# A change to a kernel

A Trainium2 kernel in raw Bass. Each change is traced through the code before it is run; then its result is given, and at the end why.

## The inputs

From the reference program:

~~~python
kernel_name = 'mk_adj_preln_d2_adj_r2_a67a7a'
_drawn_inputs = setup_inputs
def setup_inputs(seed: int=0):
    np.random.seed(seed)
    _w = jnp.asarray
    def _rec_inputs():
        import jax
        import jax.numpy as jnp
        _gk = jax.random.key(seed)
        x = -0.0005207 + 1.001 * jax.random.normal(jax.random.fold_in(_gk, 1), (4096, 128), jnp.float32)
        _a = jax.random.bernoulli(jax.random.fold_in(_gk, 2), 0.00390625, (4096, 4096))
        adj = _a.astype(jnp.int32)
        return (x, adj)
    x, adj = _rec_inputs()
    def _L0_gnn_setup():
        import jax, jax.numpy as jnp
        import numpy as np
        NEG_INF = -9000000000000000.0
        key = jax.random.key(seed)
        k1, k2, k3, k4 = jax.random.split(key, 4)
        N, F_IN, F_OUT = (4096, 128, 128)
        x = jax.random.normal(k1, (N, F_IN), dtype=jnp.float32)
        adj = jax.random.randint(k2, (N, N), 0, 2, dtype=jnp.int32)
        W = jax.random.normal(k3, (F_OUT, F_IN), dtype=jnp.float32) * (1.0 / np.sqrt(F_IN))
        a = jax.random.normal(k4, (2 * F_OUT,), dtype=jnp.float32) * (1.0 / np.sqrt(2 * F_OUT))
        return {'x': x, 'adj': adj, 'W': W, 'a': a}
    _L0_gnn_all = _L0_gnn_setup()
    _L0_gnn_in = {k: v for k, v in _L0_gnn_all.items() if k in ('W', 'a')}
    del _L0_gnn_all
    def _L1_gnn_setup():
        import jax, jax.numpy as jnp
        import numpy as np
        N = 4096
        IN_FEATS = 128
        OUT_FEATS = 128
        key = jax.random.key(seed)
        k_adj, k_x, k_att, k_w = jax.random.split(key, 4)
        adjacency = jax.random.randint(k_adj, (N, N), 0, 2, dtype=jnp.int32)
        inputs = jax.random.normal(k_x, (N, IN_FEATS), dtype=jnp.float32)
        attention_projection = jax.random.normal(k_att, (N, N), dtype=jnp.float32)
        W = jax.random.normal(k_w, (IN_FEATS, OUT_FEATS), dtype=jnp.float32) / np.sqrt(IN_FEATS)
        b = jnp.zeros((OUT_FEATS,), dtype=jnp.float32)
        return {'adjacency': adjacency, 'inputs': inputs, 'attention_projection': attention_projection, 'W': W, 'b': b}
    _L1_gnn_all = _L1_gnn_setup()
    _L1_gnn_in = {k: v for k, v in _L1_gnn_all.items() if k in ('W', 'b')}
    del _L1_gnn_all
    return {'x': x, 'adj': adj, 'L0_gnn_W': _L0_gnn_in['W'], 'L0_gnn_a': _L0_gnn_in['a'], 'L1_gnn_W': _L1_gnn_in['W'], 'L1_gnn_b': _L1_gnn_in['b']}
def setup_inputs(seed=0):
    import zlib
    import numpy as np
    out = dict(_drawn_inputs(seed))
    spreads = {'L1_gnn_b': (0.0, 0.553)}
    factors = {}
    for name, (base, spread) in spreads.items():
        noise = np.random.default_rng([zlib.crc32(name.encode()), seed]).standard_normal(out[name].shape)
        drawn = base * np.exp(spread * noise) if base else spread * noise
        out[name] = jnp.asarray(drawn.astype(out[name].dtype))
    for name, factor in factors.items():
        out[name] = (out[name] * factor).astype(out[name].dtype)
    return out
~~~

## The kernel

This version passes the check below. Parts that the changes do not touch are left out, as marked.

~~~python
from contextlib import ExitStack
import concourse.bass as bass
from concourse import mybir
ALU = mybir.AluOpType
ACT = mybir.ActivationFunctionType
F32 = mybir.dt.float32
F16 = mybir.dt.float16
F8 = mybir.dt.float8e4
U8 = mybir.dt.uint8
U32 = mybir.dt.uint32
I32 = mybir.dt.int32
AX_X = mybir.AxisListType.X
P = 128
N = 4096
F = 128
NJ = N // P
IG = 512
NG = N // IG
NB = IG // P
CJ = 4
NCH = NJ // CJ
# ... lines 22 to 24 left out
KEEP = NG // 2
SLOTS = KEEP + 1
MERGED = NG - 1 - KEEP
# ... lines 28 to 30 left out
ORDER = [KEEP - 1, NG - 1] + [g for m in range(MERGED) for g in (KEEP + m, m)]
ROUNDS = [(g, 0, NB) for g in ORDER[:-1]] + [(ORDER[-1], b, NB // 2) for b in (0, NB // 2)]
SC = 4096.0
EPS = 1e-5
W = F + 1
# ... lines 36 to 50 stand in the diff
    eng.wait_ge(sem, level)
    eng.reg_add(level, level, step)
def gat_sum_kernel(nc, x_in, adj_in, w0_in, w0t_in, a_in, w1_in, b1_in, out, s_dram):
    with ExitStack() as ctx:
        def sb(name, shape, dt):
            return ctx.enter_context(nc.sbuf_tensor(name, shape, dt))
        def ps(name):
            return ctx.enter_context(nc.psum_tensor(name, [P, 512], F32))
        def sem(name):
            return ctx.enter_context(nc.semaphore(name))
        M = sb("M", [P, SLOTS * NJ * IG], U8)
# ... lines 62 to 65 left out
        s_row = sb("s_row", [P, N], F32)
        s_now = sb("s_now", [P, IG], F32)
        XAB = sb("XAB", [P, 2 * NJ * 2 * W], F16)
        XA = XAB[:, 0:NJ * 2 * W].rearrange("p (j k w) -> p j k w", k=2, w=W)
        XB = XAB[:, NJ * 2 * W:].rearrange("p (j k w) -> p j k w", k=2, w=W)
        h2 = sb("h2", [P, NJ * 2 * F], F16)
        x = sb("x", [P, NJ * F], F32)
        ident = sb("ident", [P, P], F32)
# ... lines 74 to 79 left out
        wa = sb("wa", [P, 2 * F + 2], F32)
        st = sb("st", [P, NJ * 6], F32)
        mv = sb("mv", [P, NJ * 2], F32)
        ve = sb("ve", [P, NJ], F32)
        rs = sb("rs", [P, NJ], F32)
# ... lines 85 to 93 stand in the diff
        bsj = sb("bsj", [P, NJ], F32)
        et = sb("et", [P, 3 * NJ], F32)
        Fs = sb("Fs", [P, 2 * NJ], F32)
        Gs = sb("Gs", [P, 2 * NJ], F32)
        Es = sb("Es", [P, 2 * NJ], F32)
# ... lines 99 to 108 left out
        tt = sb("tt", [P, NB * F], F32)
        hc = M[:, (SLOTS - 1) * NJ * IG:SLOTS * NJ * IG].bitcast(F32)
        work = M[:, (SLOTS - 2) * NJ * IG:(SLOTS - 1) * NJ * IG].bitcast(F32)
# ... lines 112 to 117 left out
        aux = [ps(f"aux{b}") for b in range(4)]
# ... lines 119 to 132 left out
        wa_summed = sem("wa_summed")
        wa_made = sem("wa_made")
# ... lines 135 to 137 left out
        hc_made = sem("hc_made")
        ht_turned = sem("ht_turned")
        ht_by_act = sem("ht_by_act")
        ht_by_dve = sem("ht_by_dve")
        cols_summed = sem("cols_summed")
        x_devs = sem("x_devs")
        scores_made = sem("scores_made")
        si_made = sem("si_made")
# ... lines 146 to 153 stand in the diff
        less_max = sem("less_max")
        f_made = sem("f_made")
# ... lines 156 to 161 stand in the diff
        hn4_made = sem("hn4_made")
# ... lines 163 to 169 stand in the diff
        pool_epi = sem("pool_epi")
        devs_made = sem("devs_made")
        act_scaled = sem("act_scaled")
        act_high = sem("act_high")
        row_made = sem("row_made")
# ... lines 175 to 178 left out
        xab_made = sem("xab_made")
# ... lines 180 to 195 left out
        EPI = 3
# ... lines 197 to 200 left out
        def apart_of(m):
            w = NJ * IG
            return XAB[:, :].bitcast(U8)[:, m * w:(m + 1) * w] if m < 2 else s_row[:, :].bitcast(U8)
        block = ctx.enter_context(nc.Block())
        @block.sync
        def _(sp):
            for q in range(XQ):
                w = QB * F
                sp.dma_start(x[:, q * w:(q + 1) * w], x_in[:, q * w:(q + 1) * w]).then_inc(x_here[q], 16)
            def load(g, h):
                b = h % RAW
                sp.dma_start(raw[:, b * HJ * IG:(b + 1) * HJ * IG],
                             adj_in[ds(g * P, P), h * HJ * IG:(h + 1) * HJ * IG]).then_inc(raw_here[b], 16)
            for h in range(RAW):
                load(0, h)
# ... lines 216 to 235 stand in the diff
                    load(g, h)
            for r, (g, b0, nb) in enumerate(ROUNDS):
                sp.wait_ge(o_made, blocks_before(r + 1))
                cols = slice(g * IG + b0 * F, g * IG + (b0 + nb) * F)
                sp.dma_start(out[:, cols], x[:, cols]).then_inc(stored, 16)
            sp.wait_ge(stored, 16 * len(ROUNDS))
        @block.gpsimd
        def _(pool):
# ... lines 244 to 246 left out
            p.memset(lone[:, F:W], float(N)).then_inc(consts, 1)
            p.memset(ident[:, :], 0.0).then_inc(consts, 1)
            pool.wait_ge(consts, 4)
            p.affine_select(out=ident[:, :], in_=ident[:, :], compare_op=ALU.not_equal, fill=1.0,
                            base=0, pattern=[[-1, P]], channel_multiplier=1).then_inc(ident_made, 1)
            def x_deviations(q):
                r = slice(q * QB, (q + 1) * QB)
                pool.wait_ge(x_stats, q + 1)
                p.tensor_scalar(ve[:, r], mv3[:, r, 1], EPS, 1.0, ALU.add, ALU.mult).then_inc(pool_pro, 1)
                pool.wait_ge(pool_pro, q + 1)
                p.tensor_tensor(rs[:, r], ve[:, r], half[:, :], ALU.pow).then_inc(x_devs, 1)
            def four(t, c):
                return t[:, c * IG:(c + 1) * IG].rearrange("p (b f) -> p b f", f=F)
            def spread(t, o):
                return t[:, o:o + NB].unsqueeze(2).to_broadcast([P, NB, F])
            def sum_hn(c):
                pool.wait_ge(hc_made, c + 1)
                if c == 0:
                    p.tensor_tensor(four(hsum, 0), four(hc, 0), spread(rs, 0), ALU.mult).then_inc(hsum_made, 1)
                    return
                pool.wait_ge(hsum_made, c)
                p.tensor_tensor(four(hn4, 0), four(hc, c), spread(rs, c * NB), ALU.mult).then_inc(hn4_made, 1)
                pool.wait_ge(hn4_made, c)
                p.tensor_tensor(hsum, hsum, hn4, ALU.add).then_inc(hsum_made, 1)
            def scaled_f(m):
                c, k = divmod(m, 2)
                if m >= HF:
# ... lines 274 to 297 stand in the diff
                pool.wait_ge(mask_made, (g * NCH + c + 1) * 2)
                p.tensor_tensor(own, own, new, ALU.add).then_inc(merged, 1)
            def deviations(g):
                pool.wait_ge(var_made, g + 1)
                p.tensor_scalar(gve[:, :], gmv3[:, :, 1], EPS, 1.0, ALU.add, ALU.mult).then_inc(pool_epi, 1)
# ... lines 303 to 311 stand in the diff
                for c in range(NCH):
                    merge(g, c)
                    if c == NCH // 2 - 1:
                        deviations(g - 1)
            deviations(NG - 2)
            deviations(NG - 1)
        @block.scalar
        def _(act):
# ... lines 320 to 327 stand in the diff
                    ins = a(hc[:, j * F:(j + 1) * F], x[:, j * F:(j + 1) * F], ACT.Relu, bias=nm[:, j:j + 1])
# ... lines 329 to 337 stand in the diff
                act.wait_ge(act_keys, g * NCH)
                a(s_now[:, :], s_row[:, ds(g * IG, IG)], ACT.Copy).then_inc(row_now, 1)
            def keys_free(g, c, t):
                if c == 0:
                    act.wait_ge(row_now, g + 1)
                if not (isinstance(t, int) and t < 2):
                    act.wait_ge(neg_made, t - 1)
            def keys(c, n=KACT):
                o = (c % 2) * CH
                for k in range(n):
                    j = c * CJ + k
                    last = a(key[:, o + k * IG:o + (k + 1) * IG].bitcast(F8), s_now[:, :], ACT.Relu,
                             bias=bsj[:, j:j + 1], scale=BIG, saturate=False)
                last.then_inc(act_keys, 1)
            def mask(g, h, late=False):
                b = h % RAW
                act.wait_ge(raw_here[b], 16 * (g * (2 * NCH // RAW) + h // RAW + 1))
                a(M[:, ds(slot(g, late) + h * HJ * IG, HJ * IG)],
                  raw[:, b * HJ * IG:(b + 1) * HJ * IG],
                  ACT.Copy, scale=float(TWO if late else ONE)).then_inc(mask_made, 1)
# ... lines 358 to 360 left out
            def high_part(g, b):
                act.wait_ge(block_summed, g * (NCH * NB) + ((NCH - 1) * NB + b + 1))
                a(u[:, b * W:(b + 1) * W], acc[b][:, 0:W], ACT.Copy,
                  scale=Es[:, ds(g * NB + b, 1)]).then_inc(u_high, 1)
            def turned(g):
                act.wait_ge(u_turned, g + 1)
                a(uT[:, :], aux[2][:, :], ACT.Copy).then_inc(ut_here, 1)
            def centred(g):
                act.wait_ge(devs_made, 2 * g + 2)
                for b in range(NB):
                    last = a(tt[:, b * F:(b + 1) * F], x[:, ds(g * IG + b * F, F)], ACT.Relu,
                             bias=gnm[:, b:b + 1], scale=SC)
                last.then_inc(act_scaled, 1)
                act.wait_ge(act_scaled, g + 1)
                for b in range(NB):
# ... lines 376 to 381 stand in the diff
                    act.wait_ge(hf_first, 1)
                else:
                    act.wait_ge(hf_made, m)
                a((XA, XB)[k][:, c * NB:(c + 1) * NB, 0, 0:F],
                  hf[:, (m % HF) * IG:(m % HF + 1) * IG].rearrange("p (b f) -> p b f", f=F),
                  ACT.Copy).then_inc(xab_high, 1)
            act.wait_ge(row_summed, 1)
            a(s_row[:, 0:IG], aux[0][:, :], ACT.Copy).then_inc(row_made, 1)
            a(s_now[:, :], aux[0][:, :], ACT.Copy).then_inc(row_now, 1)
            masks(0, 0)
# ... lines 392 to 401 stand in the diff
            for c in range(NCH - 1):
# ... lines 403 to 421 stand in the diff
            def next_group(g, late=False, reused=False):
                row_for_keys(g)
                if reused:
                    slot_free(g, 0)
                keys_free(g, 0, g * NCH)
                masks(g, 0, late)
                keys(0)
            def group(g, late=False, reused=False):
                if reused:
                    slot_free(g, 1)
                keys_free(g, 1, g * NCH + 1)
                mask(g, 2, late)
                high_part(g - 1, 0)
                mask(g, 3, late)
                high_part(g - 1, 1)
                high_part(g - 1, 2)
                high_part(g - 1, 3)
                keys(1)
                for c in range(2, NCH):
                    if reused:
                        slot_free(g, c)
                    keys_free(g, c, g * NCH + c)
                    masks(g, c, late)
                    keys(c)
                    if c == 4:
# ... lines 447 to 465 stand in the diff
            centred(NG - 1)
            for r, (g, _, nb) in enumerate(ROUNDS):
                act.wait_ge(agg_summed, r + 1)
                if r >= 1:
                    act.wait_ge(y_made, r)
                one = 2.0 if g >= KEEP else 1.0
                a(uT[:, 0:nb * P], aux[r % 4][:, 0:nb * P], ACT.Copy, scale=1.0 / (one * SC)).then_inc(agg_here, 1)
        @block.vector
# ... lines 474 to 482 stand in the diff
                ins.then_inc(dve_pro, 1)
            def settle():
                dve.wait_ge(dve_pro, n[0])
            dve.wait_ge(a_here, 16)
            for k in range(2):
                v.tensor_copy(uT[:, k * F:(k + 1) * F], a2[:, k:k + 1].to_broadcast([P, F])).then_inc(a_spread, 1)
            def statistics(q):
                r = slice(q * QB, (q + 1) * QB)
                dve.wait_ge(x_here[q], 16)
                for j in range(q * QB, (q + 1) * QB):
                    last = v.bn_stats(st[:, j * 6:(j + 1) * 6], x[:, j * F:(j + 1) * F])
                last.then_inc(stats_made, 1)
                dve.wait_ge(stats_made, q + 1)
                for j in range(q * QB, (q + 1) * QB):
                    last = v.bn_aggr(mv[:, 2 * j:2 * j + 2], st[:, j * 6:(j + 1) * 6])
# ... lines 498 to 513 stand in the diff
                v.tensor_copy(hT[:, g * IG:(g + 1) * IG], acc[g][:, :]).then_inc(ht_by_dve, 1)
            cols = aux[1][:, 0:2 * NT * NB].rearrange("p (j k) -> p j k", k=2)
            sj = s_cols[:, NJ:2 * NJ]
            early = NT * NB
# ... lines 518 to 547 stand in the diff
                    j = c * CJ + k
                    last = v.tensor_scalar(key[:, o + k * IG:o + (k + 1) * IG], s_row[:, ds(g * IG, IG)],
                                           nsj[:, j:j + 1], float(KEY), ALU.is_gt, ALU.mult)
                last.then_inc(keys_made, 1)
            def low_of_f(m):
                c, k = divmod(m, 2)
                X = (XA, XB)[k]
                dve.wait_ge(xab_high, m + 1)
                v.tensor_tensor(X[:, c * NB:(c + 1) * NB, 1, 0:F],
                                hf[:, (m % HF) * IG:(m % HF + 1) * IG].rearrange("p (b f) -> p b f", f=F),
                                X[:, c * NB:(c + 1) * NB, 0, 0:F], ALU.subtract).then_inc(xab_made, 1)
            def split_pos(g, c, t, late=False):
                o = (c % 2) * CH
                m = M[:, ds(slot(g, late) + c * CH, CH)].bitcast(U32)
# ... lines 562 to 577 left out
            def gather(g, blocks):
                for b in blocks:
                    ub = u[:, b * W:(b + 1) * W]
                    dve.wait_ge(u_high, g * NB + b + 1)
                    v.scalar_tensor_tensor(ub, acc[b][:, W:2 * W], Es[:, ds(g * NB + b, 1)], ub,
                                           ALU.mult, ALU.add).then_inc(u_low, 1)
                for b in blocks:
                    ub = u[:, b * W:(b + 1) * W]
                    dve.wait_ge(u_low, g * NB + b + 1)
                    v.scalar_tensor_tensor(ub, acc[b][:, 2 * W:3 * W], Es[:, ds(g * NB + (NJ + b), 1)], ub,
                                           ALU.mult, ALU.add).then_inc(u_made, 1)
            def complete(g):
# ... lines 590 to 592 left out
                dve.wait_ge(dve_epi, g * EPI + 1)
# ... lines 594 to 599 left out
            def residual(g):
                dve.wait_ge(att_made, g + 1)
                dve.wait_ge(dve_epi, g * EPI + 2)
# ... lines 603 to 609 left out
                else:
                    wait_next(dve, x1_made, x1_due, 1)
# ... lines 612 to 614 left out
                if isinstance(g, int):
                    dve.wait_ge(dve_epi, g * EPI + 3)
                else:
                    wait_next(dve, dve_epi, stats_due, EPI)
# ... lines 619 to 621 left out
            def low_normal(g):
                dve.wait_ge(act_high, g + 1)
                for b in range(NB):
                    last = v.scalar_tensor_tensor(h2[:, ds(g * 2 * IG + (2 * b + 1) * F, F)],
                                                  tt[:, b * F:(b + 1) * F], grs[:, b:b + 1],
                                                  h2[:, ds(g * 2 * IG + 2 * b * F, F)],
                                                  ALU.mult, ALU.subtract)
# ... lines 629 to 635 stand in the diff
            v.tensor_scalar(et[:, 0:NJ], sj, S[:, 0:1], None, ALU.subtract).then_inc(less_max, 1)
            dve.wait_ge(rsc_made, 1)
            dve.wait_ge(f_made, 2)
            v.tensor_tensor(Gs[:, :].rearrange("p (k j) -> p k j", k=2), Fs[:, :].rearrange("p (k j) -> p k j", k=2),
                            rsc[:, :].unsqueeze(1).to_broadcast([P, 2, NJ]), ALU.mult).then_inc(g_made, 1)
            dve.wait_ge(g_made, 1)
            v.tensor_tensor(hf[:, 0:IG].rearrange("p (b f) -> p b f", f=F),
# ... lines 643 to 683 stand in the diff
            def group(g, late=False):
                t = g * NCH
                keys(g, 1, t + 1)
                split(g, 0, t, late)
                gather(g - 1, [0])
                gather(g - 1, [1])
                gather(g - 1, [2, 3])
                split(g, 1, t + 1, late)
                complete(g - 1)
                for c in range(2, NCH):
                    keys(g, c, t + c)
                    if c == NCH - 1 and not (isinstance(g, int) and g == NG - 1):
                        keys(g + 1, 0, t + NCH)
                    split(g, c, t + c, late)
                    if c == 4:
# ... lines 699 to 710 stand in the diff
            gather(NG - 1, [0])
            gather(NG - 1, [1, 2])
            gather(NG - 1, [3])
            complete(NG - 1)
            residual(NG - 1)
            low_normal(NG - 1)
            dve.wait_ge(block_summed, NG * NCH * NB)
            dve.wait_ge(merged, MERGED * NCH)
# ... lines 719 to 725 left out
            for r, (g, b0, nb) in enumerate(ROUNDS):
# ... lines 727 to 730 left out
                for b in range(nb):
                    v.tensor_tensor(tt[:, b * F:(b + 1) * F], acc[r % 2][:, b * F:(b + 1) * F], b1[:, :],
                                    ALU.add).then_inc(y_used, 1)
                for b in range(nb):
                    dve.wait_ge(y_used, before + b + 1)
                    xb = x[:, g * IG + (b0 + b) * F:g * IG + (b0 + b + 1) * F]
                    v.scalar_tensor_tensor(xb, tt[:, b * F:(b + 1) * F], 0.0, xb, ALU.max,
                                           ALU.add).then_inc(o_made, 1)
        @block.tensor
        def _(pe):
            mm = nc.tensor.matmul
# ... lines 742 to 750 left out
            for k in range(2):
                last = mm(aux[3][:, k * F:(k + 1) * F], uT[:, k * F:(k + 1) * F], w0[:, :], start=True, stop=True,
                          skip_group_check=True)
            mm(aux[3][:, 2 * F:2 * F + 2], w0[:, :], a2[:, :], start=True, stop=True,
               skip_group_check=True).then_inc(wa_summed, 1)
            def turn_x(g):
                pe.wait_ge(hc_made, g + 1)
                for b in range(NB):
                    j = g * NB + b
                    last = nc.tensor.transpose(acc[g][:, b * P:(b + 1) * P], hc[:, j * F:(j + 1) * F], ident[:, :])
                last.then_inc(ht_turned, 1)
            def cols(g):
                for b in range(NB):
                    j = g * NB + b
# ... lines 765 to 770 stand in the diff
            pe.wait_ge(wa_made, 1)
            pe.wait_ge(ht_by_act, 1)
            cols(0)
# ... lines 774 to 795 stand in the diff
                    pe.wait_ge(neg_made, t + 1)
                else:
                    wait_next(pe, neg_made, chunks_due, 1)
                if isinstance(t, int):
                    pe.wait_ge(xab_made, 2 * c + 2)
                for b in range(NB):
                    if c == 0:
                        if not isinstance(t, int):
                            wait_next(pe, u_made, banks_due, 1)
                    for k in range(CJ):
# ... lines 806 to 812 left out
                        mm(acc[b][:, 2 * W:3 * W], dn, XB[:, j, 0, :], start=False, stop=False,
                           skip_group_check=True)
                        last = mm(acc[b][:, 2 * W:3 * W], dn, XB[:, j, 1, :], start=False, stop=end,
                                  skip_group_check=True)
                    last.then_inc(block_summed, 1)
            def turn(g):
                pe.wait_ge(u_whole, g + 1)
                for b in range(NB):
                    last = nc.tensor.transpose(aux[2][:, b * P:(b + 1) * P], u[:, b * W:b * W + F], ident[:, :])
                last.then_inc(u_turned, 1)
            def project(g):
                pe.wait_ge(ut_here, g + 1)
                for b in range(NB):
                    last = mm(aux[3][:, b * F:(b + 1) * F], uT[:, b * P:(b + 1) * P], w0t[:, :],
                              start=True, stop=True, skip_group_check=True)
                last.then_inc(att_made, 1)
            for c in range(NCH):
# ... lines 830 to 844 stand in the diff
                    chunk(g, c, g * NCH + c)
                    if c == 1:
                        turn(g - 1)
                    if c == 2:
                        project(g - 1)
            def project_y(r):
# ... lines 851 to 853 left out
                for b in range(ROUNDS[r][2]):
                    last = mm(acc[r % 2][:, b * F:(b + 1) * F], uT[:, b * P:(b + 1) * P], w1[:, :],
                              start=True, stop=True, skip_group_check=True)
                last.then_inc(y_made, 1)
            def aggregate(r, j):
# ... lines 859 to 863 left out
                if j == 0 and r >= 2:
                    pe.wait_ge(apart, min(r, NG - 1) - 1)
# ... lines 866 to 882 left out
            pe.wait_ge(h2_made, NG)
# ... lines 884 to 894 left out
def kernel(x, adj, L0_gnn_W, L0_gnn_a, L1_gnn_W, L1_gnn_b):
# ... lines 896 to 901 left out
    arrays = {
        "x_dram": flat(x.reshape(NJ, P, F).transpose(1, 0, 2)).reshape(P, NJ * F),
        "adj_dram": flat(adj.T.reshape(NJ, P, NG, IG).transpose(2, 1, 0, 3)).reshape(NG * P, NJ * IG),
# ... lines 905 to 908 left out
        "b1_dram": flat(b1),
    }
    nc = bacc.Bacc("TRN2", target_bir_lowering=False, num_devices=1)
# ... lines 912 to 918 stand in the diff
    return flat(got.reshape(P, NJ, F).transpose(1, 0, 2)).reshape(N, F)
~~~

## The check

Each version is built for the chip and then run in the instruction-level simulator with its race detector on. The run must end, and the outputs must be finite and agree with the reference within bounds. A version can fail by a data race, a semaphore race, a deadlock, NaN or inf, wrong values, a read of memory that it has not written, or a refusal by the build. The simulator fills memory that was never written with NaN and refuses most reads of bytes that still belong to an earlier tile. The race detector takes semaphore waits and drains, with what follows from them, as order. Queue order serves between TensorE's matmuls and transposes, except in the row-tile case below; on another engine it does not order a compute instruction's write after an earlier compute instruction's read, whatever the distance. It also counts as data races, when nothing orders them, two engines on one PSUM bank and 32-partition quadrant, reads included; two matmuls from different row tiles of one tiling mode into one bank and quadrant; and two Pool instructions in which different Q7 cores both read or both write the same 16 partitions, the cores being counted from each operand's start partition. A wait on an engine's compute instruction covers its earlier compute instructions. Most reads of SBUF or PSUM bytes last written under another tensor's name are refused, padding included.

## Change 1, to the kernel above

~~~diff
--- before.py
+++ after.py
@@ -36,15 +36,12 @@
 XQ = 4
 QB = NJ // XQ
 HF = 4
-NT = 4
-SI_CHUNK = 5
+NT = 3
 KACT = 1
-WARM = 16
+WARM = 8
 BIG = 2.0 ** 120
 def ds(start, size):
     return bass.ds(start, size)
-def keys0(c):
-    return KACT + 1 if c < NT else KACT
 def blocks_before(r):
     return sum(nb for _, _, nb in ROUNDS[:r])
 def wait_next(eng, sem, level, step):
@@ -85,9 +82,10 @@
         rsc = sb("rsc", [P, NJ], F32)
         nm = sb("nm", [P, NJ], F32)
         half = sb("half", [P, QB], F32)
-        s_raw = sb("s_raw", [P, 2 * NJ], F32)
+        sj_raw = sb("sj_raw", [P, NJ], F32)
         s_cols = sb("s_cols", [P, 2 * NJ], F32)
-        s_turned = sb("s_turned", [NJ, P], F32)
+        s_turned = sb("s_turned", [NT * NB, P], F32)
+        si_squares = sb("si_squares", [P, NJ], F32)
         nsj = sb("nsj", [P, NJ], F32)
         smx = sb("smx", [P, 1], F32)
         S = sb("S", [P, 1], F32)
@@ -146,8 +144,11 @@
         si_turned = sem("si_turned")
         s_turned_made = sem("s_turned_made")
         row_summed = sem("row_summed")
-        row_sent = [sem(f"row_sent{k}") for k in range(2)]
-        row_here = [sem(f"row_here{k}") for k in range(2)]
+        si_added = sem("si_added")
+        si_late = sem("si_late")
+        si_squared = sem("si_squared")
+        row_sent = sem("row_sent")
+        row_here = sem("row_here")
         sj_made = sem("sj_made")
         smax_made = sem("smax_made")
         smax_spread = sem("smax_spread")
@@ -156,6 +157,7 @@
         rsc_made = sem("rsc_made")
         g_made = sem("g_made")
         hf_first = sem("hf_first")
+        f_high = sem("f_high")
         f_cols = sem("f_cols")
         hf_made = sem("hf_made")
         xab_high = sem("xab_high")
@@ -163,7 +165,7 @@
         hsum_made = sem("hsum_made")
         lone_summed = sem("lone_summed")
         lone_made = sem("lone_made")
-        e_args = sem("e_args")
+        e_steps = sem("e_steps")
         e_made = sem("e_made")
         row_now = sem("row_now")
         act_keys = sem("act_keys")
@@ -216,20 +218,9 @@
             sp.dma_start(w0t[:, :], w0t_in).then_inc(w_here, 16)
             sp.dma_start(w1[:, :], w1_in).then_inc(w_here, 16)
             sp.dma_start(b1[:, :], b1_in.partition_broadcast(P)).then_inc(w_here, 16)
-            def send_row(k, rows):
-                sp.wait_ge(s_turned_made, 2 + k)
-                sp.dma_start(s_dram[k, 0:rows * P].rearrange("(j p) -> j p", p=P),
-                             s_turned[0:rows, :]).then_inc(row_sent[k], 16)
             for h in range(RAW, 2 * NCH):
-                if h == 10:
-                    send_row(0, NT * NB)
-                if h == 12:
-                    sp.wait_ge(row_sent[0], 16)
-                    sp.dma_start(s_row[:, IG:NT * IG],
-                                 s_dram[0, IG:NT * IG].partition_broadcast(P)).then_inc(row_here[0], 16)
                 sp.wait_ge(mask_made, h - RAW + 1)
                 load(0, h)
-            send_row(1, NJ)
             with sp.Fori(1, NG) as g:
                 for h in range(2 * NCH):
                     sp.wait_ge(mask_made, g * 2 * NCH + (h - RAW + 1))
@@ -274,24 +265,6 @@
                     pool.wait_ge(xab_made, m - HF + 1)
                 p.tensor_tensor(four(hf, m % HF), four(hc, c), spread(Gs, k * NJ + c * NB),
                                 ALU.mult).then_inc(hf_made, 1)
-            x_deviations(0)
-            x_deviations(1)
-            pool.wait_ge(x_devs, 2)
-            sum_hn(0)
-            sum_hn(1)
-            x_deviations(2)
-            sum_hn(2)
-            x_deviations(3)
-            pool.wait_ge(x_devs, 4)
-            p.tensor_scalar(rsc[:, :], rs[:, :], SC, 0.0, ALU.mult, ALU.add).then_inc(rsc_made, 1)
-            sum_hn(3)
-            pool.wait_ge(g_made, 1)
-            for m in range(1, HF):
-                scaled_f(m)
-            for m in range(HF, 2 * NCH):
-                if m % 2 == 0 and m // 2 >= NT:
-                    sum_hn(m // 2)
-                scaled_f(m)
             def merge(g, c):
                 own = M[:, (g - KEEP) * NJ * IG + c * CH:(g - KEEP) * NJ * IG + (c + 1) * CH].bitcast(U32)
                 new = M[:, KEEP * NJ * IG + c * CH:KEEP * NJ * IG + (c + 1) * CH].bitcast(U32)
@@ -303,9 +276,69 @@
                 p.tensor_scalar(gnm[:, :], gmv3[:, :, 0], -SC, 0.0, ALU.mult, ALU.add).then_inc(devs_made, 1)
                 pool.wait_ge(pool_epi, g + 1)
                 p.tensor_tensor(grs[:, :], gve[:, :], half[:, 0:NB], ALU.pow).then_inc(devs_made, 1)
-            pool.wait_ge(row_sent[1], 16)
-            pool.dma_start(s_row[:, NT * IG:], s_dram[1, NT * IG:].partition_broadcast(P)).then_inc(row_here[1], 16)
-            for g in range(KEEP - 1):
+            steps = [0]
+            def e_step(ins):
+                steps[0] += 1
+                ins.then_inc(e_steps, 1)
+            def e_args(lo, hi):
+                e, d = et[:, NJ + lo:NJ + hi], et[:, 2 * NJ + lo:2 * NJ + hi]
+                e_step(p.tensor_scalar(e, s_cols[:, lo:hi], S[:, 0:1], 1.0, ALU.add, ALU.mult))
+                pool.wait_ge(e_steps, steps[0])
+                e_step(p.tensor_scalar(ve[:, lo:hi], e, 0.2, 0.0, ALU.mult, ALU.add))
+                pool.wait_ge(e_steps, steps[0])
+                e_step(p.tensor_tensor(d, ve[:, lo:hi], e, ALU.subtract))
+                pool.wait_ge(e_steps, steps[0])
+                e_step(p.tensor_scalar(e, d, -1.0, 0.0, ALU.mult, ALU.min))
+                pool.wait_ge(e_steps, steps[0])
+                e_step(p.tensor_scalar(d, d, 1.0, 0.0, ALU.mult, ALU.min))
+            def late_scores():
+                k = NJ - early
+                pool.wait_ge(lone_summed, 1)
+                pool.wait_ge(xab_made, 2 * NCH)
+                prod = work[:, 0:k * F].rearrange("p (b f) -> p b f", f=F)
+                p.tensor_tensor(prod, hc[:, early * F:].rearrange("p (b f) -> p b f", f=F),
+                                wa[:, 0:F].unsqueeze(1).to_broadcast([P, k, F]), ALU.mult).then_inc(si_added, 1)
+                half_of, n = F // 2, 1
+                while half_of >= 1:
+                    pool.wait_ge(si_added, n)
+                    p.tensor_tensor(prod[:, :, 0:half_of], prod[:, :, 0:half_of], prod[:, :, half_of:2 * half_of],
+                                    ALU.add).then_inc(si_added, 1)
+                    half_of, n = half_of // 2, n + 1
+                pool.wait_ge(si_added, n)
+                p.tensor_tensor(s_cols[:, early:NJ], prod[:, :, 0], rs[:, early:], ALU.mult).then_inc(si_late, 1)
+            early = NT * NB
+            x_deviations(0)
+            x_deviations(1)
+            pool.wait_ge(x_devs, 2)
+            sum_hn(0)
+            x_deviations(2)
+            sum_hn(1)
+            x_deviations(3)
+            pool.wait_ge(x_devs, 4)
+            p.tensor_scalar(rsc[:, :], rs[:, :], SC, 0.0, ALU.mult, ALU.add).then_inc(rsc_made, 1)
+            sum_hn(2)
+            sum_hn(3)
+            pool.wait_ge(g_made, 1)
+            for m in range(1, HF):
+                scaled_f(m)
+            for m in range(HF, 2 * NCH):
+                if m % 2 == 0 and m // 2 >= 4:
+                    sum_hn(m // 2)
+                scaled_f(m)
+            pool.wait_ge(less_max, 1)
+            pool.wait_ge(si_made, 2)
+            e_args(0, early)
+            late_scores()
+            pool.wait_ge(si_late, 1)
+            e_args(early, NJ)
+            deviations(0)
+            pool.wait_ge(si_squared, 1)
+            for q in range(P // 32):
+                pool.dma_start(s_dram.rearrange("(j q p) -> q j p", q=P // 32, p=32)[q],
+                               si_squares[q * 32:(q + 1) * 32, :]).then_inc(row_sent, 16)
+            pool.wait_ge(row_sent, 16 * (P // 32))
+            pool.dma_start(s_row[:, NT * IG:], s_dram[NT * IG:].partition_broadcast(P)).then_inc(row_here, 16)
+            for g in range(1, KEEP - 1):
                 deviations(g)
             pool.wait_ge(neg_made, KEEP * NCH)
             for g in range(KEEP, KEEP + MERGED):
@@ -320,8 +353,7 @@
             a = nc.scalar.activation
             act.dma_start(a2[:, :], a_in).then_inc(a_here, 16)
             act.dma_start(w0[:, :], w0_in).then_inc(w0_here, 16)
-            act.wait_ge(wa_summed, 1)
-            a(wa[:, :], aux[3][:, 0:2 * F + 2], ACT.Copy).then_inc(wa_made, 1)
+            early = NT * NB
             for q in range(XQ):
                 act.wait_ge(nm_made, q + 1)
                 for j in range(q * QB, (q + 1) * QB):
@@ -329,9 +361,11 @@
                     if j % NB == NB - 1:
                         ins.then_inc(hc_made, 1)
                 if q == 0:
+                    act.wait_ge(wa_summed, 1)
+                    a(wa[:, :], aux[3][:, 0:2 * F + 2], ACT.Copy).then_inc(wa_made, 1)
                     act.wait_ge(ht_turned, 1)
                     a(hT[:, 0:IG], acc[0][:, :], ACT.Copy).then_inc(ht_by_act, 1)
-                if q == 1:
+                if q == 2:
                     act.wait_ge(si_turned, 1)
                     a(s_turned[0:NB, :], aux[0][0:NB, 0:P], ACT.Copy).then_inc(s_turned_made, 1)
             def row_for_keys(g):
@@ -376,6 +410,9 @@
                     last = a(h2[:, ds(g * 2 * IG + 2 * b * F, F)], tt[:, b * F:(b + 1) * F], ACT.Copy,
                              scale=grs[:, b:b + 1])
                 last.then_inc(act_high, 1)
+            def made_e(lo, hi):
+                a(Es[:, :].rearrange("p (k j) -> p k j", k=2)[:, :, lo:hi],
+                  et[:, NJ:].rearrange("p (k j) -> p k j", k=2)[:, :, lo:hi], ACT.Exp).then_inc(e_made, 1)
             def high_of_f(m):
                 c, k = divmod(m, 2)
                 if m == 0:
@@ -392,10 +429,14 @@
             mask(0, 2)
             act.wait_ge(sj_made, 2)
             keys_free(0, 0, 0)
-            keys(0, keys0(0))
+            keys(0)
             act.wait_ge(less_max, 1)
             a(Fs[:, 0:NJ], et[:, 0:NJ], ACT.Exp).then_inc(f_made, 1)
             a(Fs[:, NJ:], et[:, 0:NJ], ACT.Exp, scale=0.2).then_inc(f_made, 1)
+            for k, X in enumerate((XA, XB)):
+                a(X[:, :, 0, F], Fs[:, k * NJ:(k + 1) * NJ], ACT.Copy, scale=SC).then_inc(f_high, 1)
+            act.wait_ge(si_turned, 2)
+            a(s_turned[:, :], aux[0][0:early, 0:P], ACT.Copy).then_inc(s_turned_made, 1)
             mask(0, 3)
             high_of_f(0)
             high_of_f(1)
@@ -403,19 +444,14 @@
                 high_of_f(2 * c + 2)
                 high_of_f(2 * c + 3)
                 keys_free(0, c + 1, c + 1)
-                keys(c + 1, keys0(c + 1))
+                keys(c + 1)
                 if c + 2 < NCH:
                     masks(0, c + 2)
-                if c in (1, SI_CHUNK):
-                    k, rows = (0, NT * NB) if c == 1 else (1, NJ)
-                    act.wait_ge(si_turned, 2 + k)
-                    if k:
-                        act.wait_ge(row_sent[0], 16)
-                    a(s_turned[0:rows, :], aux[0][0:rows, 0:P], ACT.Copy).then_inc(s_turned_made, 1)
-                if c == SI_CHUNK:
-                    act.wait_ge(e_args, 1)
-                    a(Es[:, :], et[:, NJ:3 * NJ], ACT.Exp).then_inc(e_made, 1)
-            act.wait_ge(row_here[0], 16)
+                if c < NT - 1:
+                    act.wait_ge(row_summed, c + 2)
+                    a(s_row[:, (c + 1) * IG:(c + 2) * IG], aux[1 - c][:, :], ACT.Copy).then_inc(row_made, 1)
+            act.wait_ge(e_steps, 5)
+            made_e(0, early)
             act.wait_ge(e_made, 1)
             def slot_free(g, c):
                 act.wait_ge(merged, (g - KEEP - 1) * NCH + (c + 1))
@@ -447,19 +483,21 @@
                         turned(g - 1)
                     if c == 6:
                         centred(g - 1)
+            act.wait_ge(row_made, NT)
             next_group(1)
-            with act.Fori(1, KEEP - 1) as g:
+            group(1)
+            act.wait_ge(e_steps, 10)
+            made_e(early, NJ)
+            act.wait_ge(e_made, 2)
+            act.wait_ge(row_here, 16)
+            with act.Fori(2, KEEP) as g:
+                next_group(g)
                 group(g)
-                next_group(g + 1)
-            group(KEEP - 1)
-            act.wait_ge(row_here[1], 16)
             next_group(KEEP, late=True)
             group(KEEP, late=True)
-            next_group(KEEP + 1, late=True, reused=True)
-            with act.Fori(KEEP + 1, NG - 1) as g:
+            with act.Fori(KEEP + 1, NG) as g:
+                next_group(g, late=True, reused=True)
                 group(g, late=True, reused=True)
-                next_group(g + 1, late=True, reused=True)
-            group(NG - 1, late=True, reused=True)
             for b in range(NB):
                 high_part(NG - 1, b)
             turned(NG - 1)
@@ -474,9 +512,7 @@
         def _(dve):
             v = nc.vector
             x1_due = dve.alloc_register("x1_due")
-            dve.reg_mov(x1_due, 1)
             stats_due = dve.alloc_register("stats_due")
-            dve.reg_mov(stats_due, 3)
             n = [0]
             def step(ins):
                 n[0] += 1
@@ -498,16 +534,17 @@
                 last.then_inc(x_stats, 1)
                 dve.wait_ge(x_stats, q + 1)
                 v.tensor_scalar(nm[:, r], mv3[:, r, 0], -1.0, None, ALU.mult).then_inc(nm_made, 1)
-            sums = [0]
-            def scores(k, j0, j1):
-                if sums[0]:
-                    dve.wait_ge(scores_made, sums[0])
-                sums[0] += 1
-                for j in range(j0, j1):
+            calls = [0]
+            def scores(g):
+                if calls[0] >= 2:
+                    dve.wait_ge(scores_made, calls[0] - 1)
+                calls[0] += 1
+                dve.wait_ge(hc_made, g + 1)
+                for j in range(g * NB, (g + 1) * NB):
                     last = v.tensor_tensor_reduce(
                         out=products[:, j % QB * F:(j % QB + 1) * F], in0=hc[:, j * F:(j + 1) * F],
-                        in1=wa[:, k * F:(k + 1) * F], scale=1.0, scalar=0.0, op0=ALU.mult, op1=ALU.add,
-                        accum_out=s_raw[:, k * NJ + j:k * NJ + j + 1])
+                        in1=wa[:, F:2 * F], scale=1.0, scalar=0.0, op0=ALU.mult, op1=ALU.add,
+                        accum_out=sj_raw[:, j:j + 1])
                 last.then_inc(scores_made, 1)
             def turned_x(g):
                 dve.wait_ge(ht_turned, g + 1)
@@ -518,30 +555,27 @@
             statistics(0)
             statistics(1)
             statistics(2)
+            turned_x(1)
             dve.wait_ge(cols_summed, 1)
             dve.wait_ge(x_devs, 1)
             v.tensor_tensor(s_cols[:, 0:NB], cols[:, 0:NB, 0], rs[:, 0:NB], ALU.mult).then_inc(si_made, 1)
-            turned_x(1)
             statistics(3)
             turned_x(2)
-            turned_x(3)
             dve.wait_ge(wa_made, 1)
-            dve.wait_ge(hc_made, early // NB + 2)
-            scores(1, early, early + QB)
-            for g in range(NT + 2, NG):
-                dve.wait_ge(hc_made, g + 1)
-                scores(1, g * NB, (g + 1) * NB)
+            for g in range(NT, NG):
+                scores(g)
             dve.wait_ge(cols_summed, NT)
             dve.wait_ge(x_devs, XQ)
             step(v.tensor_tensor(sj[:, 0:early], cols[:, :, 1], rs[:, 0:early], ALU.mult))
-            dve.wait_ge(scores_made, sums[0])
-            step(v.tensor_tensor(sj[:, early:], s_raw[:, NJ + early:2 * NJ], rs[:, early:], ALU.mult))
+            dve.wait_ge(scores_made, NG - NT)
+            step(v.tensor_tensor(sj[:, early:], sj_raw[:, early:], rs[:, early:], ALU.mult))
             settle()
             step(v.reduce_max(smx[:, :], sj, AX_X))
             settle()
             v.tensor_scalar(tt[:, 0:P], ident[:, :], smx[:, 0:1], None, ALU.mult).then_inc(smax_made, 1)
             v.tensor_scalar(bsj[:, :], sj, BIG, None, ALU.mult).then_inc(sj_made, 1)
             v.tensor_scalar(nsj[:, :], sj, -1.0, None, ALU.mult).then_inc(sj_made, 1)
+            v.tensor_tensor(s_cols[:, NB:early], cols[:, NB:, 0], rs[:, NB:early], ALU.mult).then_inc(si_made, 1)
             def keys(g, c, t, n=KACT):
                 o = (c % 2) * CH
                 for k in range(n, CJ):
@@ -629,7 +663,7 @@
                 last.then_inc(h2_made, 1)
             dve.wait_ge(row_made, 1)
             dve.wait_ge(sj_made, 2)
-            keys(0, 0, 0, keys0(0))
+            keys(0, 0, 0)
             dve.wait_ge(smax_spread, 1)
             step(v.reduce_max(S[:, :], aux[2][:, 0:P], AX_X))
             settle()
@@ -643,41 +677,20 @@
                             hc[:, 0:IG].rearrange("p (b f) -> p b f", f=F),
                             Gs[:, 0:NB].unsqueeze(2).to_broadcast([P, NB, F]), ALU.mult).then_inc(hf_first, 1)
             split(0, 0, 0, False)
+            low_of_f(0)
+            dve.wait_ge(f_high, 2)
             for k, X in enumerate((XA, XB)):
-                fk = Fs[:, k * NJ:(k + 1) * NJ]
-                v.tensor_scalar(X[:, :, 0, F], fk, SC, None, ALU.mult).then_inc(f_cols, 1)
-            for k, X in enumerate((XA, XB)):
-                fk = Fs[:, k * NJ:(k + 1) * NJ]
-                dve.wait_ge(f_cols, 1 + k)
-                v.scalar_tensor_tensor(X[:, :, 1, F], fk, SC, X[:, :, 0, F], ALU.mult,
-                                       ALU.subtract).then_inc(f_cols, 1)
-            low_of_f(0)
+                last = v.scalar_tensor_tensor(X[:, :, 1, F], Fs[:, k * NJ:(k + 1) * NJ], SC, X[:, :, 0, F],
+                                              ALU.mult, ALU.subtract)
+            last.then_inc(f_cols, 1)
             low_of_f(1)
-            v.tensor_tensor(s_cols[:, NB:early], cols[:, NB:, 0], rs[:, NB:early], ALU.mult).then_inc(si_made, 1)
             for c in range(NCH - 1):
-                keys(0, c + 1, c + 1, keys0(c + 1))
+                keys(0, c + 1, c + 1)
                 low_of_f(2 * c + 2)
                 split_pos(0, c + 1, c + 1)
                 low_of_f(2 * c + 3)
                 split_neg(0, c + 1, c + 1)
-                if early + c * NB < NJ:
-                    scores(0, early + c * NB, early + (c + 1) * NB)
-                if early + (c + 1) * NB == NJ:
-                    dve.wait_ge(scores_made, sums[0])
-                    v.tensor_tensor(s_cols[:, early:NJ], s_raw[:, early:NJ], rs[:, early:NJ],
-                                    ALU.mult).then_inc(si_made, 1)
-                    dve.wait_ge(si_made, 3)
-                    step(v.tensor_scalar(et[:, NJ:2 * NJ], s_cols[:, 0:NJ], S[:, 0:1], None, ALU.add))
-                    settle()
-                    step(v.scalar_tensor_tensor(tt[:, 0:NJ], et[:, NJ:2 * NJ], 0.2, et[:, NJ:2 * NJ],
-                                                ALU.mult, ALU.max))
-                    settle()
-                    step(v.scalar_tensor_tensor(et[:, 2 * NJ:], et[:, NJ:2 * NJ], 0.2, tt[:, 0:NJ],
-                                                ALU.mult, ALU.subtract))
-                    settle()
-                    v.tensor_tensor(et[:, NJ:2 * NJ], et[:, NJ:2 * NJ], tt[:, 0:NJ],
-                                    ALU.subtract).then_inc(e_args, 1)
-            dve.wait_ge(row_here[0], 16)
+            dve.wait_ge(row_made, NT)
             keys(1, 0, NCH)
             dve.wait_ge(lone_summed, 1)
             v.tensor_copy(lone[:, 0:F], aux[1][:, P:2 * P]).then_inc(lone_made, 1)
@@ -699,12 +712,18 @@
                         residual(g - 1)
                     if c == 6:
                         low_normal(g - 1)
-            with dve.Fori(1, KEEP - 1) as g:
+                    if c == 3 and isinstance(g, int) and g == 1:
+                        dve.wait_ge(si_late, 1)
+                        v.transpose(si_squares[:, :], s_cols[:, 0:NJ]).then_inc(si_squared, 1)
+            def loop_from(g):
+                dve.reg_mov(x1_due, g)
+                dve.reg_mov(stats_due, g * EPI)
+            group(1)
+            dve.wait_ge(row_here, 16)
+            loop_from(2)
+            with dve.Fori(2, KEEP) as g:
                 group(g)
-            dve.wait_ge(row_here[1], 16)
-            group(KEEP - 1)
-            dve.reg_mov(x1_due, KEEP)
-            dve.reg_mov(stats_due, KEEP * EPI)
+            loop_from(KEEP)
             with dve.Fori(KEEP, NG - 1) as g:
                 group(g, late=True)
             group(NG - 1, late=True)
@@ -765,6 +784,12 @@
                     last = mm(aux[1][:, 2 * j:2 * j + 2], hT[:, j * P:(j + 1) * P], wa[:, 2 * F:2 * F + 2],
                               start=True, stop=True, skip_group_check=True)
                 last.then_inc(cols_summed, 1)
+            def row(g):
+                for b in range(NB):
+                    j, k = g * NB + b, NB if g == 0 else NT * NB
+                    last = mm(aux[g % 2][:, b * P:(b + 1) * P], ident[0:k, j:j + 1].to_broadcast([k, P]),
+                              s_turned[0:k, :], start=True, stop=True, skip_group_check=True)
+                last.then_inc(row_summed, 1)
             pe.wait_ge(ident_made, 1)
             turn_x(0)
             turn_x(1)
@@ -774,22 +799,22 @@
             turn_x(2)
             pe.wait_ge(si_made, 1)
             nc.tensor.transpose(aux[0][0:NB, 0:P], s_cols[:, 0:NB], ident[:, :]).then_inc(si_turned, 1)
-            turn_x(3)
             pe.wait_ge(ht_by_dve, 1)
             cols(1)
             pe.wait_ge(s_turned_made, 1)
-            for b in range(NB):
-                last = mm(aux[0][:, b * P:(b + 1) * P], ident[0:NB, b:b + 1].to_broadcast([NB, P]),
-                          s_turned[0:NB, :], start=True, stop=True, skip_group_check=True)
-            last.then_inc(row_summed, 1)
-            for g in range(2, NT):
-                pe.wait_ge(ht_by_dve, g)
-                cols(g)
+            row(0)
+            pe.wait_ge(ht_by_dve, 2)
+            cols(2)
             pe.wait_ge(smax_made, 1)
             mm(aux[2][:, 0:P], ones[:, :], tt[:, 0:P], start=True, stop=True,
                skip_group_check=True).then_inc(smax_spread, 1)
+            pe.wait_ge(si_made, 2)
+            pe.wait_ge(row_now, 1)
+            nc.tensor.transpose(aux[0][0:NT * NB, 0:P], s_cols[:, 0:NT * NB], ident[:, :]).then_inc(si_turned, 1)
+            pe.wait_ge(s_turned_made, 2)
+            row(1)
             warm(WARM)
-            pe.wait_ge(f_cols, 4)
+            pe.wait_ge(f_cols, 1)
             def chunk(g, c, t):
                 o = (c % 2) * CH
                 if isinstance(t, int):
@@ -830,15 +855,13 @@
                 chunk(0, c, c)
                 if c == 6:
                     pe.wait_ge(hsum_made, NG)
+                    pe.wait_ge(row_made, 2)
                     for b in range(NB):
                         last = mm(aux[1][:, P:2 * P], ones[:, :], hsum[:, b * F:(b + 1) * F], start=(b == 0),
                                   stop=(b == NB - 1), skip_group_check=True)
                     last.then_inc(lone_summed, 1)
-                if c in (0, SI_CHUNK - 1):
-                    rows = NT * NB if c == 0 else NJ
-                    pe.wait_ge(si_made, 2 if c == 0 else 3)
-                    pe.wait_ge(row_now if c == 0 else s_turned_made, 1 if c == 0 else 2)
-                    nc.tensor.transpose(aux[0][0:rows, 0:P], s_cols[:, 0:rows], ident[:, :]).then_inc(si_turned, 1)
+                if c == 0:
+                    row(2)
             pe.wait_ge(w_here, 48)
             with pe.Fori(1, NG) as g:
                 for c in range(NCH):
@@ -912,7 +935,7 @@
     args = [nc.dram_tensor(k, t.shape, mybir.dt.from_np(t.dtype), kind="ExternalInput").ap()
             for k, t in arrays.items()]
     out = nc.dram_tensor("out_dram", (P, NJ * F), F32, kind="ExternalOutput").ap()
-    s_dram = nc.dram_tensor("s_dram", (2, N), F32, kind="Internal").ap()
+    s_dram = nc.dram_tensor("s_dram", (N,), F32, kind="Internal").ap()
     gat_sum_kernel(nc, *args, out, s_dram)
     r = run_bass_kernel_spmd(nc, [arrays], core_ids=[0])
     got = r.results[0]["out_dram"]
~~~

### Trace

**Step 1, the hunks in order.**
- Constants: `NT` 4→3, `WARM` 16→8, `SI_CHUNK` and `keys0` removed.
- Buffers: `s_raw` becomes `sj_raw` [P,32]; `s_turned` gets 12 rows; `si_squares` [P,32] is new. SBUF columns stay equal: 64 before, 32+32 after.
- Semaphores: `si_added`, `si_late`, `si_squared`, `f_high` and `e_steps` arrive, `row_sent`/`row_here` become single, and `e_args` is now a Pool function.
- SP: both `send_row` calls and the first row load are removed.
- ACT: `wa` moves, the `f_high` copies are new, `s_turned` is copied twice, `s_row` comes from `aux[1]` and `aux[0]`, `made_e` works in two parts, and group 1 is peeled.
- DVE: new `scores(g)`, `f_cols` now counts 1, the exponent arguments are gone, a transpose is added in group 1, and `loop_from` is new.
- PE: `row(g)` into `aux[g % 2]`, and a wait on `row_made` before `lone`.
- `s_dram` becomes (N,).

**Step 2, does the new prologue order deadlock?** ACT q=0 gives `hc_made` 2, then waits on `wa_summed` (needs only DVE's `uT` and the weights) and `ht_turned` 1. PE gets `wa_made` and `ht_by_act` and runs `cols(0)`. DVE has done statistics 0 to 2 and `turned_x(1)`, gets `cols_summed` 1 and gives `si_made` 1. PE transposes, giving `si_turned` 1. ACT at q=2 gives `s_turned_made` 1, and `row(0)` runs. `turned_x(2)` feeds `cols(2)`, so `cols_summed` is 3. `scores` runs g=3..7, five increments, against `wait_ge(scores_made, NG - NT)` = 5. The reuse of `products` (j%8) at the third call waits for the first. No cycle appears.

**Step 3, banks `aux[0]` and `aux[1]`.** The second transpose into `aux[0]` waits for `row_now` 1, which follows both ACT copies from that bank. `row(1)` overwrites `cols` in `aux[1]`; DVE's last read of it increments `si_made` to 2, awaited by PE before the transpose. `row(2)` overwrites `aux[0]` after `s_turned_made` 2. ACT reads `aux[1]` at c=0 with `row_summed` 2, then `aux[0]` at c=1 with 3. `lone` writes `aux[1]` after `row_made` 2. Each conflict has its wait. The bank used by `warm` is on an unprinted line.

**Step 4, are the row values right?** In `row`, j runs 4..7 and 8..11 and `ident[0:12, j]` selects row j of `s_turned`. ACT overwrites `s_turned` only after `si_turned` 2, which PE issues after `row(0)`; that semaphore covers the read.

**Step 5, the F columns.** On ACT, consecutive lines now read:
`a(Fs[:, 0:NJ], et[:, 0:NJ], ACT.Exp).then_inc(f_made, 1)`
`a(Fs[:, NJ:], et[:, 0:NJ], ACT.Exp, scale=0.2).then_inc(f_made, 1)`
`a(X[:, :, 0, F], Fs[:, k * NJ:(k + 1) * NJ], ACT.Copy, scale=SC).then_inc(f_high, 1)`, twice.

Before, these columns were made by DVE, behind `dve.wait_ge(f_made, 2)`. Now ACT reads `Fs` that ACT itself has just written. Is there a wait between? The last ACT wait before is `less_max` 1, which precedes both Exp instructions; the next is `si_turned` 2, after both copies. Nothing on ACT waits on `f_made`.

Copy k=0 reads `Fs[:, 0:32]`, written two instructions earlier; copy k=1 reads `Fs[:, 32:64]`, likewise two earlier. Does queue order serve? The check grants that to TensorE and takes waits and drains elsewhere. The Trainium skill's VectorE page measures a same-engine read-after-write as stale without a semaphore, a ScalarE accumulator output among the cases. It also reports that one intervening DVE op removed the staleness, so silicon might return right values here. That observation is no semaphore edge. DVE's `f_high` wait orders DVE only. The pair write `Fs` / read `Fs` therefore has no semaphore order.

**Step 6, the Pool exponent chain.** With e=s+S, `d` = 0.2e−e = −0.8e; then `e` = min(0.8e,0) and `d` = min(−0.8e,0), the same as e−max and 0.2e−max. Every dependent step waits on `e_steps`; five per call match ACT's 5 and 10. `S` is covered by `less_max`, and `s_cols[:, 0:12]` by `si_made` 2.

**Step 7, `late_scores`.** `prod` takes 20·128 = 2560 floats of `work`, which has 4096. Pool waits for `lone_summed` and `xab_made` 16 first, so `hsum` and `hf` are consumed. The sum halves 64..1: seven adds, `si_added` ends at 8 and n=8 is awaited. Slots 3 and 4 (`work`, `hc`) are written by masks of groups 3 and 4, after ACT's `e_steps` 10. That order holds.

**Step 8, the late row.** DVE's 32×32 transpose puts column j, partitions 32q.., in partition 32q+j; the store to `(j q p)` at [q] lands at j·128+32q+p. Waits are 64 for four stores and `row_here` 16 before s_row columns 1536.. are read. DVE's transpose at c=3 of group 1 needs only `si_late`; `deviations(0)` needs `var_made` 1 from c=4. Pool then sends the row while ACT waits after `group(1)`. No cycle. `group(1)` reads rows 1 and 2 only, with `row_made` 3 awaited by both engines.

**Step 9, registers and Es.** `loop_from(2)` sets 2 and 6, the values that follow residual(0)'s 1 and 3. High parts of groups 0 to 2 use Es columns below 12, from the first `made_e`; later ones come after `e_made` 2.

**Step 10, weighing.** Deadlock, bank order, arithmetic and late-row paths close on printed lines. What stays open is the ACT copy reading `Fs` with no wait on `f_made`. The pair is there on every schedule, and met early, before chunk 0 is multiplied. The forecast is that the race detector reports a data race on `Fs` between ACT's Exp and its Copy; the remaining doubt is whether the detector credits ACT's queue order for a read after a write.

Verdict before the run: it fails with a data race (chance of passing: 17 in 100).

### Result

The version failed with a data race.

~~~text
RaceCondition: Single-core race (core 0)
READ(Fs) without proper synchronization with prior op WRITE(Fs) which is Activation instruction #44, but this READ is only synchronized with Activation instructions through #39.
Prior Instruction I-534 : ACT Activation wait:S[less_max]>=1 out=[dt.float32@Fs_set:[[64, 128], [1, 32]]] in=[dt.float32@et_set:[[96, 128], [1, 32]], 0, 1, 0] func=ActivationFunctionType.Exp  update:S[f_made]++1
Current Instruction I-536 : ACT Activation out=[dt.float16@XAB_set+128:[[16512, 128], [258, 32]]] in=[dt.float32@Fs_set:[[64, 128], [1, 32]], 0, 4096, 0] func=ActivationFunctionType.Copy  update:S[f_high]++1
~~~

## Trying a fix

Step 5 found this fault. The READ is I-536, the `f_high` Copy for k=0; the WRITE is I-534, Activation #44, updating `f_made`. The read is synchronized only through #39. A wait on `f_made` at 2 must precede both Copies, since k=1 reads the second Exp's half.

~~~diff
--- before.py
+++ after.py
@@ -434,4 +434,5 @@
             a(Fs[:, 0:NJ], et[:, 0:NJ], ACT.Exp).then_inc(f_made, 1)
             a(Fs[:, NJ:], et[:, 0:NJ], ACT.Exp, scale=0.2).then_inc(f_made, 1)
+            act.wait_ge(f_made, 2)
             for k, X in enumerate((XA, XB)):
                 a(X[:, :, 0, F], Fs[:, k * NJ:(k + 1) * NJ], ACT.Copy, scale=SC).then_inc(f_high, 1)
~~~

Both Exps increment `f_made` before the new wait, and nothing else in print does, so level 2 is reached without another engine and no deadlock can come of it. Both halves of `Fs` are then ordered before the Copies, and DVE's existing wait is untouched. The remaining risk is a later fault hidden by the first: the bank of `warm`, the aliases of `products`, or the late row. The printed waits there look complete, so passing is likely. Chance of passing: 80 in 100.

The patched version passed the check.

The pass confirms the missing order on `Fs` and rules out, in the simulator, the forecast's later faults; the try's remarks on `warm` and `products` guess at left-out lines. The patched version was not run on a chip. The wait cures the fault. "A wait on `f_made` at 2 must precede both Copies" is too strong: level 1 serves k=0.

## Why change 1 failed

The check's rule decides: between compute instructions, order comes from waits and drains, with what follows from them, and queue order serves only between TensorE's matmuls and transposes, except in the row-tile case. Before the change, `dve.wait_ge(f_made, 2)` stood before DVE's reads of `Fs`; it does not guard reads moved to ACT.

Harm on a chip is unsettled. The Trainium skill's ScalarE page says back-to-back ACTIVATEs overlap by about 93 ns, but here one ACT instruction lies between each write and its read.

The trace in hindsight. Step 5 decided it and holds. The result settles the doubt in step 10: the detector does not credit ACT's queue order for a read after a write. The patched version passes with only the added wait, so the simulator finds no fault in the deadlock, bank and late-row paths of steps 2 to 9. Step 3 left the bank of `warm` open, so step 10 goes too far in saying that the bank order closes on printed lines. Step 7's waits are printed, but where `hsum` and `hf` lie and what `slot` returns are not. Step 8's claim about `var_made` rests partly on left-out lines.

To carry over. When work moves from one engine to the engine that produced its input, the consumer's old cross-engine wait does not move with it. Check that a wait or a drain orders the new reader after the write; between compute instructions, queue order serves only for TensorE's matmuls and transposes, except in the row-tile case.
